# A change to a kernel

A Trainium2 kernel in raw Bass. Each change is traced through the code before it is run; then its result is given, and at the end why.

## The kernel

This version passes the check below. Parts that the changes do not touch are left out, as marked.

~~~python
from contextlib import ExitStack
import concourse.bass as bass
from concourse import mybir
from concourse.alu_op_type import AluOpType as ALU
def adaln_attention_ffn_kernel(
    nc: bass.Bass,
    x: bass.AP,
    cond_index: bass.AP,
    label_index: bass.AP,
    w_cond: bass.AP,
    w_qkv: bass.AP,
    w_dense: bass.AP,
# ... lines 13 to 20 left out
):
    f32, f16, i32 = mybir.dt.float32, mybir.dt.float16, mybir.dt.int32
    ACT = mybir.ActivationFunctionType
    AX = mybir.AxisListType
    RED = bass.bass_isa.ReduceOp
    P = 128
    B, S, E = x.shape
    NCOND = w_cond.shape[0]
    NLAB, _, R = lora_a.shape
    HEADS, KV, D = 32, 8, 128
    G = HEADS // KV
    NC = E // P
    TOK = B * S
    TILES = TOK // P
    TB = P // S
    BB = 8
    BT = BB * S
    BTILES = BT // P
    BLOCKS = B // BB
    WT = G + 2 + NC
# ... lines 41 to 45 left out
    EVAC = 2.0 ** -24
# ... lines 47 to 51 left out
    with ctx:
        def sb(name, shape, dt=f32):
            return ctx.enter_context(nc.sbuf_tensor(name, shape, dt))
        def pb(name, shape, dt=f32):
# ... lines 56 to 60 left out
        CL = sb("CL", [P, NC, TOK], f16)
        WN = [sb(f"WN{p}", [P, WT, E]) for p in range(2)]
# ... lines 63 to 70 left out
        PT = sb("PT", [P, BB, P], f16)
# ... lines 72 to 82 left out
        M = sb("M", [P, NC, E])
        LA = sb("LA", [P, NC, NLAB, R])
        LB = sb("LB", [P, E])
        bias = sb("bias", [P, E])
        onehot = sb("onehot", [P, TILES, NLAB])
        xtab = sb("xtab", [P, 4, TILES])
        unscale = sb("unscale", [P, 2, TILES])
        fsum = sb("fsum", [P, 16])
        wts = [sb(f"wts{p}", [P, WT]) for p in range(2)]
        label = sb("label", [P, TILES, TB], i32)
        cidx = sb("cidx", [P, 1], i32)
        xmaxs = sb("xmaxs", [P, 10])
        wmaxs = sb("wmaxs", [P, WT // 2])
# ... lines 96 to 99 left out
        wbase_n = chf[:, 0:NC * E].rearrange("p (c e) -> p c e", c=NC)
        wffn_f = chf[:, NC * E:2 * NC * E].rearrange("p (c e) -> p c e", c=NC)
        wffn_t = chf[:, 2 * NC * E:3 * NC * E].rearrange("p (c e) -> p c e", c=NC)
        wffn_q = chf[:, 3 * NC * E:4 * NC * E].bitcast(i32).rearrange("p (c e) -> p c e", c=NC)
        clf = CL[:, :, :].rearrange("p c t -> p (c t)").bitcast(f32)
        lorab_n = clf[:, 0:NC * R].rearrange("p (c r) -> p c r", c=NC)
        lorab_4 = clf[:, 512:512 + NC * P].rearrange("p (c j r) -> p c j r", c=NC, j=4)
        wcond_n = clf[:, 256:384]
# ... lines 108 to 137 stand in the diff
        pT = pb("pT", [P, 512])
        pA = [pb(f"pA{n}", [P, 512]) for n in range(2)]
        pD = pb("pD", [P, 512])
        pC = [pS, pT, *pA]
        pW = [pQ[1], pKV, pD, pQ[0]]
        pT16 = pT[:, :].bitcast(f16)
        names = """ffnw_in small_in la_in cond_in gath_in gath_out bd_in wn_in v_stacked
            pool_turn chain ffn_ready ffn_t ffn_tc m_done m_copied
            xmax_ready bounds_ready cscale_ready c_done c_hi c_lo onehot_ready
            stage_full w_t w_hi w_lo wscale_ready escale_ready wmax_part wmax_ready wmax_all xmax_all
            k_done q_done v_done s_done t_done a_done d_done
            k_hi k_lo q_hi q_lo v_hi v_lo pt_copied a_hi a_lo s_read s_sub exp_done p_full p_hi p_lo x2_done
            x2_max x2_scaled f_max f_all lb4_ready f_scaled m_hi m_lo xs_ready xb_ready xt_t xt_hi xt_lo y_done
            low_done low_full low_hi low_lo low_t lowt_copied yb_done yb_read ot_ready""".split()
        s = {n: sem(n) for n in names}
        XPARTS = 8
        x_in = [sem(f"x_in{n}") for n in range(XPARTS)]
        out_done = [sem(f"out_done{m}") for m in range(2)]
        FREE, FREE_DMA = 1, 16
        def half_of(par, r, h):
            if isinstance(r, int):
                return WH[par][:, r, h, :, :]
            return WH[par][:, bass.ds(r, 1), h, :, :].rearrange("p o c d -> p (o c) d")
        def two_heads(q, n):
            return q[:, :, 2 * n:2 * n + 2, :].rearrange("p b g t -> p b (g t)")
        def tile_of(x, n):
            return x[:, bass.ds(n, 1), :].rearrange("p o e -> p (o e)")
# ... lines 165 to 171 stand in the diff
                    rest(blk + base, par, blk, None)
                with eng.Fori(PREP_AT, BLOCKS) as blk:
                    rest(blk + base, par, blk, (blk + (pair * (2 * WT) + (par + 1) * WT - PREP_AT),
                                                pair * 2 + (par + 2)))
                first(base + BLOCKS, 1 - par, pair)
            begin()
            with eng.Fori(0, KV // 2 - 1) as pair:
# ... lines 179 to 184 stand in the diff
            def call(f, n, m):
                if f is not None:
                    f(n, m)
            start()
            call(here, 0, 0)
            call(last, 0, 0)
            with eng.Fori(0, TILES // 2 - 1) as pair:
                for k in range(2):
                    n = pair * 2 + (k + 1)
                    call(ahead, n + 1, k)
                    call(before, n - 1, k)
# ... lines 196 to 198 left out
            call(before, TILES - 2, 0)
            call(here, TILES - 1, 1)
            call(after, TILES - 2, 0)
            call(last, TILES - 1, 1)
            call(before, TILES - 1, 1)
            call(after, TILES - 1, 1)
        @block.sync
        def _(sp):
            sp.nop().then_inc(s["v_stacked"], FREE_DMA)
            for m in range(2):
                sp.nop().then_inc(out_done[m], FREE_DMA)
# ... lines 210 to 212 left out
            def load_weights(par, kv):
                q = w_qkv[bass.ds(kv * (G * D), G * D), :] if not isinstance(kv, int) else w_qkv[kv * G * D:(kv + 1) * G * D, :]
                k = w_qkv[bass.ds(kv * D + HEADS * D, D), :]
                v = w_qkv[bass.ds(kv * D + (HEADS + KV) * D, D), :]
                d = w_dense[:, bass.ds(kv * (G * D), G * D)]
                sp.dma_start(WN[par][:, 0:G, :], q.rearrange("(g p) e -> p g e", p=P)).then_inc(s["wn_in"], 16)
                sp.dma_start(WN[par][:, KT, :], k).then_inc(s["wn_in"], 16)
                sp.dma_start(WN[par][:, VT, :], v).then_inc(s["wn_in"], 16)
                sp.dma_start(WN[par][:, DT:WT, :], d.rearrange("(c p) e -> p c e", p=P)).then_inc(s["wn_in"], 16)
            def load_x(parts):
# ... lines 223 to 238 stand in the diff
                    sp.wait_ge(s["a_done"], (i - 1) * 2 + 2)
                for a in range(TB):
                    for j in range(4):
                        sp.dma_start(VST[j * S:(j + 1) * S, a::TB, :],
                                     VHL[a * S:(a + 1) * S, :, j // 2, :]).then_inc(s["v_stacked"], 16)
            def begin():
                stack_values(0)
                sp.wait_ge(s["c_lo"], TILES)
                load_weights(1, 1)
            def first(i, par, pair):
                stack_values(i)
                if not isinstance(pair, int):
                    kv = pair * 2 + (2 if par == 1 else 3)
                    sp.wait_ge(s["x2_done"], i * 2 + FREE)
                    load_weights(1 - par, kv)
            def rest(i, par, blk, prep):
                stack_values(i)
            steps(sp, begin, first, rest)
            with sp.Fori(0, TILES // 2) as pair:
                for n in range(2):
                    sp.wait_ge(s["ot_ready"], pair * 2 + n + 1 + FREE)
                    sp.dma_start(out_t[pair * 2 + n, :, :], OT[n]).then_inc(out_done[n], 16)
            for m in range(2):
                sp.wait_ge(out_done[m], 16 * TILES // 2 + FREE_DMA)
        @block.gpsimd
        def _(pool):
            pool.dma_start(cidx[:, :], cond_index.rearrange("(b o) -> b o", o=1)).then_inc(s["cond_in"], 16)
            turns = [0]
            def turn(ins):
                turns[0] += 1
                ins.then_inc(s["pool_turn"], 1)
                pool.wait_ge(s["pool_turn"], turns[0])
            turn(pool.memset(ident[:, :], 0.0))
            turn(pool.affine_select(out=ident[:, :], in_=ident[:, :], compare_op=ALU.not_equal, fill=1.0, base=0,
# ... lines 273 to 283 stand in the diff
                turn(pool.affine_select(out=m, in_=m, compare_op=ALU.is_ge, fill=1.0, base=0,
                                        pattern=[[-1, S]], channel_multiplier=1))
            turn(pool.tensor_scalar(mask[:, :], mask[:, :], MASKED, None, ALU.mult))
            assert turns[0] == POOL_TURNS
            def stage_tile(par, r, n):
# ... lines 289 to 294 stand in the diff
            pool.wait_ge(s["xmax_ready"], 1)
            pool.partition_all_reduce(bounds[:, 0:2], xmaxs[:, 8:10], P, RED.absmax).then_inc(s["xmax_all"], 1)
            pool.wait_ge(s["xmax_all"], 1)
            pool.wait_ge(s["f_max"], 3)
            pool.partition_all_reduce(fsum[:, 3:6], fsum[:, 0:3], P, RED.absmax).then_inc(s["f_all"], 1)
            pool.wait_ge(s["f_all"], 1)
            for kv in range(KV - 1):
# ... lines 302 to 305 left out
                with pool.Fori(0, WT) as r:
                    stage_tile((kv + 1) % 2, r, (kv + 1) * WT + r)
            pool.wait_ge(s["x2_done"], 2 * KV * BLOCKS + FREE)
            for n in range(2):
                pool.tensor_tensor(XB[n], X2[:, n, :], bias[:, :], ALU.add).then_inc(s["xb_ready"], 1)
            with pool.Fori(1, TILES // 2) as pair:
                for m in range(2):
                    n = pair * 2 + m
# ... lines 314 to 316 left out
        def _(act):
# ... lines 318 to 322 left out
            for c in range(NC):
                act.dma_start(LA[:, c, :, :], lora_a[:, c * P:(c + 1) * P, :].rearrange("l p r -> p l r")).then_inc(s["la_in"], 16)
            act.dma_start(bias[:, :], ffn_bias.rearrange("(o n) -> o n", o=1).to_broadcast([P, E])).then_inc(s["la_in"], 16)
            for c in range(NC):
                act.wait_ge(s["ffn_t"], c + 1)
                act.activation(wffn_t[:, :, c * P:(c + 1) * P], chunks(pQ[c % 2][:, :]), ACT.Copy).then_inc(s["ffn_tc"], 1)
            def weight_hi(par, r, n):
                act.wait_ge(s["w_t"], n + 1)
                act.activation(half_of(par, r, 0), chunks(pKV[:, :]), ACT.Copy,
                               scale=wts[par][:, bass.ds(r, 1)]).then_inc(s["w_hi"], 1)
            for c in range(NC):
                act.wait_ge(s["m_done"], c + 1)
                act.activation(M[:, c, :], pC[c][:, :], ACT.Copy).then_inc(s["m_copied"], 1)
            act.wait_ge(s["m_done"], NC + 1)
            act.activation(LB[:, :], pQ[0][:, :], ACT.Copy, scale=0.5).then_inc(s["m_copied"], 1)
            act.wait_ge(s["wscale_ready"], 1)
            for r in range(WT):
                act.wait_ge(s["w_t"], r + 1)
                act.activation(half_of(0, r, 0), chunks(pW[r % 4][:, :]), ACT.Copy,
                               scale=wts[0][:, r:r + 1]).then_inc(s["w_hi"], 1)
            act.wait_ge(s["cscale_ready"], 1)
            with act.Fori(0, TILES // 4) as four:
                for m in range(4):
                    n = four * 4 + m
                    act.wait_ge(s["c_done"], n + 1)
                    act.activation(CH[:, :, bass.ds(n * P, P)], chunks(pC[m][:, :]), ACT.Copy,
                                   scale=bounds[:, 6:7]).then_inc(s["c_hi"], 1)
            def values(i):
                act.wait_ge(s["v_done"], i + 1)
                act.wait_ge(s["v_stacked"], i * (16 * VDMAS) + FREE_DMA)
                act.activation(VHL[:, :, 0, :], pKV[:, 0:BTILES * D].rearrange("p (n d) -> p n d", n=BTILES),
                               ACT.Copy, scale=EVAC).then_inc(s["v_hi"], 1)
            def keys(i):
                act.wait_ge(s["k_done"], i + 1)
                act.activation(KHL[:, :, 0, :], pD[:, 0:BT].rearrange("p (b t) -> p b t", b=BB), ACT.Copy,
                               scale=EVAC).then_inc(s["k_hi"], 1)
            def queries(i, n):
                act.wait_ge(s["q_done"], i * 2 + (n + 1))
                act.activation(two_heads(QH, n), pQ[n][:, :].rearrange("p (b n) -> p b n", b=BB),
# ... lines 362 to 369 stand in the diff
                    act.activation(AH[:, :, n * P:(n + 1) * P], pA[n][:, :].rearrange("p (g n) -> p g n", g=G),
                                   ACT.Copy).then_inc(s["a_hi"], 1)
            def softmax(i, par):
                act.wait_ge(s["s_sub"], i + 1)
                act.activation(S2[:, :, :], S1[:, :, :], ACT.Exp, scale=wsc[par][:, 9:10]).then_inc(s["exp_done"], 1)
                act.wait_ge(s["p_full"], i + 1)
                act.activation(PST[:, :, 0::2, :], PR[:, :, :].unsqueeze(2).to_broadcast([P, BB, 2, S]),
                               ACT.Copy).then_inc(s["p_hi"], 1)
            def step(i, par, blk, prep):
                values(i)
                keys(i)
                queries(i, 0)
                if not isinstance(i, int) or i > 0:
                    attend(i - 1)
                    attended(i - 1)
                queries(i, 1)
                if prep is not None:
# ... lines 387 to 395 stand in the diff
            def transposed(n, m):
# ... lines 397 to 411 stand in the diff
            def low_rank(n, m):
                act.wait_ge(s["low_full"], n + 1)
                act.activation(LOWS[m][:, 0::2, :], LOWF[m].unsqueeze(1).to_broadcast([P, 2, R]),
                               ACT.Copy).then_inc(s["low_hi"], 1)
            def low_rank_t(n, m):
                act.wait_ge(s["low_t"], n + 1)
                act.activation(LOWT[m], pT16[:, 0:P], ACT.Copy).then_inc(s["lowt_copied"], 1)
            tail(act, start, scaled, low_rank_t, low_rank, None)
        @block.vector
        def _(dve):
            def chained(instructions, base):
                n = 0
                for ins in instructions:
                    n += 1
                    ins.then_inc(s["chain"], 1)
                    dve.wait_ge(s["chain"], base + n)
                return n
            def powers(src, power, inverse):
                yield dve.tensor_scalar(power, src, 1e-30, 2.0, ALU.max, ALU.mult)
# ... lines 431 to 437 left out
            def head_max(par, n):
                dve.wait_ge(s["wmax_part"], n)
                dve.tensor_reduce(wsc[par][:, 6:7], wmaxs[:, 0:DT // 2], AX.X, ALU.max).then_inc(s["wmax_ready"], 1)
                dve.tensor_reduce(wsc[par][:, 7:8], wmaxs[:, DT // 2:WT // 2], AX.X, ALU.max).then_inc(s["wmax_ready"], 1)
            def tile_scales(par):
                sc = wsc[par]
                yield from powers(sc[:, 0:2], sc[:, 2:4], sc[:, 4:6])
                for k, (lo, hi) in enumerate(((0, DT), (DT, WT))):
                    ins = dve.tensor_scalar(wts[par][:, lo:hi], sc[:, 4 + k:5 + k].to_broadcast([P, hi - lo]),
                                            SPLIT, None, ALU.mult)
                    yield ins
            def stage_scales(par):
                sc = wsc[par]
                yield dve.tensor_scalar(sc[:, 8:9], sc[:, 2:3], bounds[:, 4:5], E / SPLIT, ALU.mult, ALU.mult)
                yield dve.scalar_tensor_tensor(sc[:, 9:10], sc[:, 8:9], float(D) ** -0.5, sc[:, 8:9],
                                               ALU.mult, ALU.mult)
                yield dve.tensor_scalar(sc[:, 10:11], sc[:, 3:4], sc[:, 8:9], 1.0 / SPLIT, ALU.mult, ALU.mult)
            for name in "v_lo q_lo x2_done a_lo s_read w_lo yb_read ot_ready".split():
                dve.nop().then_inc(s[name], FREE)
            dve.wait_ge(s["ffnw_in"], 48)
            dve.wait_ge(s["small_in"], 64)
            dve.tensor_scalar(wffn_f, wffn_q, fsc[:, 1:2], fsc[:, 0:1], ALU.subtract, ALU.mult).then_inc(s["ffn_ready"], 1)
            dve.tensor_copy(lorab_4, lorab_n.unsqueeze(2).to_broadcast([P, NC, 4, R])).then_inc(s["lb4_ready"], 1)
            dve.tensor_reduce(xmaxs[:, 9:10], wcond_n, AX.X, ALU.max, apply_absolute_value=True).then_inc(s["chain"], 1)
            for l in range(NLAB):
                for a in range(TB):
                    dve.tensor_scalar(onehot[a * S:(a + 1) * S, :, l], label[a * S:(a + 1) * S, :, a], float(l), EVAC,
                                      ALU.is_equal, ALU.mult).then_inc(s["onehot_ready"], 1)
            def weight_lo(par, r, n):
                dve.wait_ge(s["w_hi"], n + 1)
                dve.scalar_tensor_tensor(half_of(par, r, 1), chunks(pKV[:, :]), wts[par][:, bass.ds(r, 1)],
                                         half_of(par, r, 0), ALU.mult, ALU.subtract).then_inc(s["w_lo"], 1)
            def x_max(n):
                dve.wait_ge(x_in[n], 16)
# ... lines 472 to 495 stand in the diff
                yield from powers(bounds[:, 0:2], bounds[:, 2:4], xmaxs[:, 0:2])
# ... lines 497 to 519 stand in the diff
            def values(i):
                dve.wait_ge(s["v_hi"], i + 1)
                low(VHL[:, :, 1, :], pKV[:, 0:BTILES * D].rearrange("p (n d) -> p n d", n=BTILES),
                    VHL[:, :, 0, :], "v_lo")
            def keys(i):
                dve.wait_ge(s["k_hi"], i + 1)
                low(KHL[:, :, 1, :], pD[:, 0:BT].rearrange("p (b t) -> p b t", b=BB), KHL[:, :, 0, :], "k_lo")
            def queries(i, n):
                dve.wait_ge(s["q_hi"], i * 2 + (n + 1))
                low(two_heads(QL, n), pQ[n][:, :].rearrange("p (b n) -> p b n", b=BB), two_heads(QH, n), "q_lo")
            def attended(i):
                for n in range(2):
                    dve.wait_ge(s["a_hi"], i * 2 + (n + 1))
                    low(AL[:, :, n * P:(n + 1) * P], pA[n][:, :].rearrange("p (g n) -> p g n", g=G),
                        AH[:, :, n * P:(n + 1) * P], "a_lo", 1.0)
            def spread(row):
                return row.unsqueeze(2).to_broadcast([P, BB, S])
            def scores(i, base):
                dve.wait_ge(s["s_done"], i + 1)
                sc = pS[:, :].rearrange("p (b h t) -> p b h t", b=BB, h=2)
                chained([dve.tensor_tensor(S1[:, :, :], sc[:, :, 0, :],
# ... lines 541 to 544 left out
                dve.tensor_tensor(S1[:, :, :], S2[:, :, :], spread(smax[:, :]), ALU.subtract).then_inc(s["s_sub"], 1)
            def probabilities(i, base):
                dve.wait_ge(s["exp_done"], i + 1)
                chained([dve.tensor_reduce(ssum[:, :], S2[:, :, :], AX.X, ALU.add)], base)
                chained([dve.reciprocal(srec[:, :], ssum[:, :])], base + 1)
                dve.tensor_tensor(PR[:, :, :], S2[:, :, :], spread(srec[:, :]), ALU.mult).then_inc(s["p_full"], 1)
                dve.wait_ge(s["p_hi"], i + 1)
                dve.tensor_tensor(PST[:, :, 1::2, :], PR[:, :, :].unsqueeze(2).to_broadcast([P, BB, 2, S]),
                                  PST[:, :, 0::2, :], ALU.subtract).then_inc(s["p_lo"], 1)
            def update(i, par, tile, n):
                dve.wait_ge(s["d_done"], i * 2 + (n + 1))
                t = X2[:, bass.ds(tile, 1), :].rearrange("p o e -> p (o e)")
                dve.scalar_tensor_tensor(t, [pD, pT][n][:, :], wsc[par][:, 10:11], t, ALU.mult, ALU.add
                                         ).then_inc(s["x2_done"], 1)
                if par == 1:
                    dve.wait_ge(s["x2_done"], i * 2 + (n + 1) + FREE)
                    dve.tensor_reduce(xtab[:, 0, bass.ds(tile, 1)], t, AX.X, ALU.max, apply_absolute_value=True
                                      ).then_inc(s["x2_max"], 1)
            PER = 4
            def step(i, par, before, blk, prep, tile, head, loads=None):
                base = i * PER + (head + used)
                values(i)
                keys(i)
# ... lines 568 to 574 stand in the diff
                    update(i - 1, before, tile, 0)
                scores(i, base)
                if before is not None:
                    update(i - 1, before, tile + 1, 1)
                probabilities(i, base + 2)
                if loads is not None:
                    dve.wait_ge(s["wn_in"], loads)
                    max_pair(1 - par, blk - 1)
            last_tile = (BLOCKS - 1) * BTILES
            dve.wait_ge(s["pool_turn"], POOL_TURNS)
            def head_steps(pair, par):
                start = pair * (2 * BLOCKS) + par * BLOCKS
                prep = pair * (2 * WT) + ((par + 1) * WT - PREP_AT)
                head = pair * (2 * per_head) + par * per_head
                with dve.Fori(1, PREP_AT) as blk:
                    step(blk + start, par, par, blk, None, (blk - 1) * BTILES, head, pair * 128 + (par + 2) * 64)
                head_max(1 - par, (pair * WT + (par + 2) * (WT // 2)))
                dve.wait_ge(s["wmax_all"], pair * 2 + (par + 2))
                base = (start + PREP_AT) * PER + (head + used)
                chained(tile_scales(1 - par), base)
                chained(stage_scales(1 - par), base + n_tiles)
                dve.tensor_copy(wsc[1 - par][:, 11:12], wts[1 - par][:, 0:1]).then_inc(s["wscale_ready"], 1)
                with dve.Fori(PREP_AT, BLOCKS) as blk:
                    step(blk + start, par, par, blk, blk + prep, (blk - 1) * BTILES, head + per_head)
                step(start + BLOCKS, 1 - par, par, 0, None, last_tile, head + per_head)
            step(0, 0, None, 0, None, None, 0)
            with dve.Fori(0, KV // 2 - 1) as pair:
                head_steps(pair, 0)
                head_steps(pair, 1)
            head_steps(KV // 2 - 1, 0)
            def folded_scales():
                yield from powers(fsum[:, 3:6], fsum[:, 6:9], fsum[:, 9:12])
                yield dve.tensor_scalar(fsum[:, 12:15], fsum[:, 9:12], SPLIT, None, ALU.mult)
                yield dve.tensor_tensor(fsum[:, 15:16], fsum[:, 7:8], fsum[:, 8:9], ALU.mult)
            def row_scales(lo, hi):
                yield from powers(*(xtab[:, k, lo:hi] for k in range(3)))
                yield dve.tensor_scalar(xtab[:, 3, lo:hi], xtab[:, 2, lo:hi], SPLIT, None, ALU.mult)
            def unscales():
                yield dve.tensor_scalar(unscale[:, 0, :], xtab[:, 1, :], fsum[:, 6:7], SPLIT ** -2, ALU.mult, ALU.mult)
                yield dve.tensor_scalar(unscale[:, 1, :], xtab[:, 1, :], fsum[:, 15:16], SPLIT ** -3 / EVAC,
                                        ALU.mult, ALU.mult)
# ... lines 616 to 630 stand in the diff
            dve.wait_ge(s["m_hi"], 3)
            dve.scalar_tensor_tensor(LAHL[:, 1, :, :], LA[:, :, :, :].rearrange("p c l r -> p c (l r)"), fsum[:, 13:14],
                                     LAHL[:, 0, :, :], ALU.mult, ALU.subtract).then_inc(s["m_lo"], 1)
# ... lines 634 to 645 stand in the diff
            done += chained(row_scales(last_tile, TILES), done)
            done += chained(unscales(), done)
            dve.nop().then_inc(s["x2_scaled"], 1)
            def low_rank(n, m):
                dve.wait_ge(s["low_done"], n + 1)
                which = onehot[:, bass.ds(n, 1), :].rearrange("p o l -> p (o l)").unsqueeze(2).to_broadcast([P, NLAB, R])
                chained([dve.tensor_tensor(LOWM, (pS, pKV)[m][:, 0:NLAB * R].rearrange("p (l r) -> p l r", l=NLAB),
                                           which, ALU.mult)], n + done)
                dve.tensor_reduce(LOWF[m], LOWM.rearrange("p l r -> p r l"), AX.X, ALU.add).then_inc(s["low_full"], 1)
                dve.wait_ge(s["low_hi"], n + 1)
                dve.tensor_tensor(LOWS[m][:, 1::2, :], LOWF[m].unsqueeze(1).to_broadcast([P, 2, R]),
                                  LOWS[m][:, 0::2, :], ALU.subtract).then_inc(s["low_lo"], 1)
            def output(n, m):
# ... lines 659 to 661 left out
                dve.scalar_tensor_tensor(OT[m], pD[:, :], unscale[:, 1, bass.ds(n, 1)], XB[m], ALU.mult, ALU.add
# ... lines 663 to 665 left out
                dve.scalar_tensor_tensor(OT[m], pA[m][:, :], unscale[:, 0, bass.ds(n, 1)], OT[m], ALU.mult, ALU.add
# ... lines 667 to 669 left out
        def _(pe):
# ... lines 671 to 692 left out
            for r in range(WT):
                if r == 3:
                    pe.wait_ge(s["m_copied"], NC + 1)
                if r >= 4:
                    pe.wait_ge(s["w_lo"], r - 3 + FREE)
# ... lines 698 to 700 left out
            def weight_tile(n, i):
                pe.wait_ge(s["stage_full"], n - WT + 1)
# ... lines 703 to 706 left out
            pe.wait_ge(s["bd_in"], 16 * TB)
            for n in range(XPARTS):
                pe.wait_ge(x_in[n], 16)
            for n in range(TILES):
                if n >= 4:
                    pe.wait_ge(s["c_lo"], n - 3)
# ... lines 713 to 727 left out
            def query(i, par, blk, g):
# ... lines 729 to 735 left out
                if g % 2:
                    last.then_inc(s["q_done"], 1)
            def transposes(i):
                pe.wait_ge(s["p_lo"], i + 1)
                pe.wait_ge(s["x2_done"], i * 2 + FREE)
                for b in range(BB):
                    last = nc.tensor.transpose(pT16[:, b * P:(b + 1) * P],
                                               PST[:, b, :, :].rearrange("p h t -> p (h t)"), ident16[:, :])
                last.then_inc(s["t_done"], 1)
            def values(i, par, blk, tiles_done):
                pe.wait_ge(s["v_lo"], i + FREE)
                if tiles_done is not None:
                    pe.wait_ge(s["w_lo"], tiles_done + FREE)
                for n in range(BTILES):
                    for c in range(NC):
                        for h, w in HL:
                            last = mm(pKV[:, n * D:(n + 1) * D], half(h, c, blk * BT + n * P, P),
                                      WH[par][:, VT, w, c, :],
                                      start=(c == 0 and w + h == 0), stop=(c == NC - 1 and h == 1))
# ... lines 755 to 763 stand in the diff
                    if b % TB == TB - 1:
                        last.then_inc(s["a_done"], 1)
            def scores(i):
                pe.wait_ge(s["k_lo"], i + 1)
                pe.wait_ge(s["q_lo"], i * 2 + 2 + FREE)
                pe.wait_ge(s["s_read"], i + FREE)
                for b in range(BB):
# ... lines 771 to 775 left out
            def dense(i, par, n):
                if n == 0 and not (isinstance(i, int) and i == KV * BLOCKS - 1):
                    pe.wait_ge(s["k_lo"], i + 2)
                pe.wait_ge(s["a_lo"], i * 2 + (n + 1) + FREE)
                for g in range(G):
                    for a, w in HL:
                        last = mm([pD, pT][n][:, :], (AH, AL)[a][:, g, n * P:(n + 1) * P],
                                  WH[par][:, DT:WT, w, g, :],
                                  start=(g == 0 and a + w == 0), stop=(g == G - 1 and a == 1))
# ... lines 785 to 790 stand in the diff
                if before is not None:
                    transposes(i - 1)
                query(i, par, blk, 2)
                if before is not None:
                    attend(i - 1)
                query(i, par, blk, 3)
                if prep is not None:
                    weight_tile(prep[0], i)
                if before is not None:
                    dense(i - 1, before, 0)
                scores(i)
                if before is not None:
                    dense(i - 1, before, 1)
            def first(i, par, pair):
                pe.wait_ge(s["w_lo"], pair * (2 * WT) + (3 - par) * WT + FREE if par == 0
# ... lines 806 to 827 stand in the diff
                nc.tensor.transpose(pT16[:, 0:P], LOWS[m].rearrange("p h t -> p (h t)"), ident16[:, :]
                                    ).then_inc(s["low_t"], 1)
            def low_products(n, m):
                pe.wait_ge(s["m_lo"], 3)
                pe.wait_ge(s["xt_lo"], n + 1)
                if not isinstance(n, int) or n >= 2:
                    pe.wait_ge(s["low_full"], n)
                for c in range(NC):
                    for h, w in HL:
                        last = mm((pS, pKV)[m][:, 0:NLAB * R], XTHL[m][:, h, c, :], LAHL[:, w, c, :],
                                  start=(c == 0 and w + h == 0), stop=(c == NC - 1 and h == 1))
                last.then_inc(s["low_done"], 1)
            def full_products(n, m):
                if not isinstance(n, int) or n >= 2:
                    pe.wait_ge(s["ot_ready"], n - 1 + FREE)
                for c in range(NC):
                    for h, w in HL:
                        last = mm(pA[m][:, :], XTHL[m][:, h, c, :], MHL[:, w, c, :],
                                  start=(c == 0 and w + h == 0), stop=(c == NC - 1 and h == 1))
                last.then_inc(s["y_done"], 1)
            def low_product(n, m):
                pe.wait_ge(s["lowt_copied"], n + 1)
                pe.wait_ge(s["yb_read"], n + FREE)
                mm(pD[:, :], LOWT[m], BST, start=True, stop=True).then_inc(s["yb_done"], 1)
# ... lines 852 to 854 left out
def kernel(**inputs):
# ... lines 856 to 864 left out
    shape = inputs["x"].shape
# ... lines 866 to 869 left out
~~~

## The check

Each version is built for the chip and then run in the instruction-level simulator with its race detector on. The run must end, and the outputs must be finite and agree with the reference within bounds. A version can fail by a data race, a semaphore race, a deadlock, NaN or inf, wrong values, a read of memory that it has not written, or a refusal by the build. The simulator fills memory that was never written with NaN and refuses most reads of bytes that still belong to an earlier tile.

## Change 1, to the kernel above

~~~diff
--- before.py
+++ after.py
@@ -108,30 +108,31 @@
         gath = clf[:, 2048:2048 + S * S]
         wn1 = WN[1][:, :, :].rearrange("p r e -> p (r e)")
         bd = wn1[:, 0:TILES * P].rearrange("p (n t) -> p n t", n=TILES)
-        at = [0]
-        def last(*shape, dt=f32):
+        at = {"c": 0, "w": 0}
+        room = {"c": clf, "w": WN[0][:, :, :].rearrange("p r e -> p (r e)")}
+        def last(*shape, dt=f32, where="c"):
             n = 1
             for k in shape:
                 n *= k
             words = n // 2 if dt == f16 else n
-            ap = clf[:, at[0]:at[0] + words]
-            at[0] += words
+            ap = room[where][:, at[where]:at[where] + words]
+            at[where] += words
             ap = ap.bitcast(f16) if dt == f16 else ap
             if len(shape) == 3:
                 ap = ap.rearrange("p (h c e) -> p h c e", h=shape[0], c=shape[1])
             return ap.rearrange("p (c e) -> p c e", c=shape[0]) if len(shape) == 2 else ap
-        MHL = last(2, NC, E, dt=f16)
-        LAHL = last(2, NC, NLAB * R, dt=f16)
-        BST = last(E, dt=f16)
-        XS = [last(E) for _ in range(2)]
-        XTHL = [last(2, NC, P, dt=f16) for _ in range(2)]
+        MHL = last(2, NC, E, dt=f16, where="w")
+        LAHL = last(2, NC, NLAB * R, dt=f16, where="w")
+        BST = last(E, dt=f16, where="w")
+        XS = [last(E, where="w") for _ in range(2)]
+        XTHL = [last(2, NC, P, dt=f16, where="w") for _ in range(2)]
         XB = [last(E) for _ in range(2)]
         OT = [last(E) for _ in range(2)]
         LOWM = last(NLAB, R)
         LOWF = [last(R) for _ in range(2)]
         LOWS = [last(4, R, dt=f16) for _ in range(2)]
         LOWT = [last(P, dt=f16) for _ in range(2)]
-        assert at[0] <= NC * TOK // 2
+        assert at["c"] <= NC * TOK // 2 and at["w"] <= WT * E
         pQ = [pb(f"pQ{n}", [P, 512]) for n in range(2)]
         pKV = pb("pKV", [P, 512])
         pS = pb("pS", [P, 512])
@@ -165,7 +166,7 @@
         def chunks(ap):
             return ap.rearrange("p (c d) -> p c d", c=NC)
         block = ctx.enter_context(nc.Block())
-        def steps(eng, begin, first, rest):
+        def steps(eng, begin, first, rest, before_last=None):
             def head(pair, par):
                 base = pair * (2 * BLOCKS) + par * BLOCKS
                 with eng.Fori(1, PREP_AT) as blk:
@@ -179,6 +180,8 @@
                 head(pair, 0)
                 head(pair, 1)
             head(KV // 2 - 1, 0)
+            if before_last is not None:
+                before_last()
             with eng.Fori(1, BLOCKS) as blk:
                 rest(blk + (KV - 1) * BLOCKS, 1, blk, None)
         def tail(eng, start, ahead, before, here, after, last=None):
@@ -223,16 +226,17 @@
                 for n in parts:
                     part = slice(n * TILES // XPARTS, (n + 1) * TILES // XPARTS)
                     sp.dma_start(X2[:, part, :], x_t[:, part, :]).then_inc(x_in[n], 16)
-            load_x(range(2))
+            load_x(range(1))
+            load_weights(0, 0)
             sp.wait_ge(s["gath_in"], 16)
             sp.dma_start(gathered, gath).then_inc(s["gath_out"], 16)
-            load_weights(0, 0)
+            load_x(range(1, 3))
             sp.wait_ge(s["gath_out"], 16)
             sp.wait_ge(s["pool_turn"], IDENTS_TURN + 1)
             src = gathered.rearrange("(n a) (c d) -> a c n d", a=TB, c=S)
             for a in range(TB):
                 sp.dma_start(bd[a * S:(a + 1) * S, :, a * S:(a + 1) * S], src[a]).then_inc(s["bd_in"], 16)
-            load_x(range(2, XPARTS))
+            load_x(range(3, XPARTS))
             def stack_values(i):
                 sp.wait_ge(s["v_lo"], i + 1 + FREE)
                 if not isinstance(i, int) or i > 0:
@@ -273,11 +277,10 @@
                                     pattern=[[-1, P]], channel_multiplier=1))
             turn(pool.tensor_copy(ident16[:, :], ident[:, :]))
             assert turns[0] == IDENTS_TURN
-            turn(pool.memset(wn1, 0.0))
             pool.wait_ge(s["cond_in"], 16)
             pool.indirect_dma_start(gath, None, w_cond.rearrange("n c d -> n (c d)"),
                                     bass.IndirectOffsetOnAxis(ap=cidx[:, 0:1], axis=0)).then_inc(s["gath_in"], 16)
-            pool.wait_ge(s["gath_in"], 16)
+            turn(pool.memset(wn1, 0.0))
             turn(pool.memset(mask[:, :], 0.0))
             for q in range(4):
                 m = mask[q * S:(q + 1) * S, :]
@@ -289,6 +292,7 @@
                 pool.wait_ge(s["w_t"], n)
                 src = WN[par][:, bass.ds(r, 1), :].rearrange("p o e -> p (o e)")
                 pool.tensor_copy(ST[:, :], src).then_inc(s["stage_full"], 1)
+            pool.wait_ge(s["gath_in"], 16)
             pool.wait_ge(s["wmax_ready"], 2)
             pool.partition_all_reduce(wsc[0][:, 0:2], wsc[0][:, 6:8], P, RED.absmax).then_inc(s["wmax_all"], 1)
             pool.wait_ge(s["wmax_all"], 1)
@@ -362,8 +366,10 @@
                                ACT.Copy, scale=EVAC).then_inc(s["q_hi"], 1)
             def attend(i):
                 act.wait_ge(s["t_done"], i + 1)
-                act.activation(PT[:, :, :], pT16[:, :].rearrange("p (b t) -> p b t", b=BB), ACT.Copy
-                               ).then_inc(s["pt_copied"], 1)
+                for n in range(2):
+                    half_b = slice(n * TB, (n + 1) * TB)
+                    act.activation(PT[:, half_b, :], pT16[:, n * TB * P:(n + 1) * TB * P].rearrange(
+                        "p (b t) -> p b t", b=TB), ACT.Copy).then_inc(s["pt_copied"], 1)
             def attended(i):
                 for n in range(2):
                     act.wait_ge(s["a_done"], i * 2 + (n + 1))
@@ -387,9 +393,13 @@
                     act.wait_ge(s["wscale_ready"], prep[1])
                     weight_hi(1 - par, blk - PREP_AT, prep[0])
                 softmax(i, par)
-            steps(act, lambda: step(0, 0, 0, None), lambda i, par, pair: step(i, par, 0, None), step)
-            attend(KV * BLOCKS - 1)
-            attended(KV * BLOCKS - 1)
+            def folded_hi():
+                act.wait_ge(s["f_scaled"], 1)
+                act.activation(MHL[:, 0, :, :], M[:, :, :], ACT.Copy, scale=fsum[:, 12:13]).then_inc(s["m_hi"], 1)
+                act.activation(LAHL[:, 0, :, :], LA[:, :, :, :].rearrange("p c l r -> p c (l r)"), ACT.Copy,
+                               scale=fsum[:, 13:14]).then_inc(s["m_hi"], 1)
+                act.activation(BST, LB[:, :], ACT.Copy, scale=fsum[:, 14:15]).then_inc(s["m_hi"], 1)
+            steps(act, lambda: step(0, 0, 0, None), lambda i, par, pair: step(i, par, 0, None), step, folded_hi)
             def scale_rows(n, m, scaled):
                 act.wait_ge(s["x2_scaled"], scaled)
                 act.activation(XS[m], tile_of(X2, n), ACT.Copy, scale=xtab[:, 3, bass.ds(n, 1)]).then_inc(s["xs_ready"], 1)
@@ -397,15 +407,12 @@
                 act.wait_ge(s["xt_t"], n + 1)
                 act.activation(XTHL[m][:, 0, :, :], chunks(pQ[m][:, :]), ACT.Copy).then_inc(s["xt_hi"], 1)
             def start():
-                act.wait_ge(s["f_scaled"], 1)
-                act.activation(MHL[:, 0, :, :], M[:, :, :], ACT.Copy, scale=fsum[:, 12:13]).then_inc(s["m_hi"], 1)
                 for n in range(2):
                     scale_rows(n, n, 1)
-                act.activation(LAHL[:, 0, :, :], LA[:, :, :, :].rearrange("p c l r -> p c (l r)"), ACT.Copy,
-                               scale=fsum[:, 13:14]).then_inc(s["m_hi"], 1)
-                act.activation(BST, LB[:, :], ACT.Copy, scale=fsum[:, 14:15]).then_inc(s["m_hi"], 1)
                 for n in range(2):
                     transposed(n, n)
+                attend(KV * BLOCKS - 1)
+                attended(KV * BLOCKS - 1)
             def scaled(n, m):
                 scale_rows(n, m, 2)
                 transposed(n, m)
@@ -472,24 +479,27 @@
                 part = slice(n * TILES // XPARTS, (n + 1) * TILES // XPARTS)
                 dve.tensor_reduce(xmaxs[:, n:n + 1], X2[:, part, :].rearrange("p n e -> p (n e)"),
                                   AX.X, ALU.max, apply_absolute_value=True).then_inc(s["chain"], 1)
+            def first_weight_lo(r):
+                dve.wait_ge(s["w_hi"], r + 1)
+                dve.scalar_tensor_tensor(half_of(0, r, 1), chunks(pW[r % 4][:, :]), wts[0][:, r:r + 1],
+                                         half_of(0, r, 0), ALU.mult, ALU.subtract).then_inc(s["w_lo"], 1)
             x_max(0)
-            x_max(1)
             dve.wait_ge(s["wn_in"], 64)
             for k in range(WT // 2):
                 max_pair(0, k)
             head_max(0, WT // 2)
-            x_max(2)
+            x_max(1)
             dve.wait_ge(s["wmax_all"], 1)
-            n_tiles = chained(tile_scales(0), 4)
+            n_tiles = chained(tile_scales(0), 3)
             dve.tensor_copy(wsc[0][:, 11:12], wts[0][:, 0:1]).then_inc(s["wscale_ready"], 1)
-            for n in range(3, XPARTS - 1):
+            for n in range(2, XPARTS - 2):
                 x_max(n)
-            for r in range(WT):
-                dve.wait_ge(s["w_hi"], r + 1)
-                dve.scalar_tensor_tensor(half_of(0, r, 1), chunks(pW[r % 4][:, :]), wts[0][:, r:r + 1],
-                                         half_of(0, r, 0), ALU.mult, ALU.subtract).then_inc(s["w_lo"], 1)
-                if r == WT // 2:
-                    x_max(XPARTS - 1)
+            for r in range(0, 3):
+                first_weight_lo(r)
+            x_max(XPARTS - 2)
+            for r in range(3, 6):
+                first_weight_lo(r)
+            x_max(XPARTS - 1)
             dve.wait_ge(s["chain"], n_tiles + 9)
             dve.tensor_reduce(xmaxs[:, 8:9], xmaxs[:, 0:8], AX.X, ALU.max).then_inc(s["xmax_ready"], 1)
             def c_scale():
@@ -497,23 +507,28 @@
                 yield dve.tensor_scalar(bounds[:, 4:5], bounds[:, 2:3], bounds[:, 3:4], float(S), ALU.mult, ALU.mult)
                 yield dve.tensor_scalar(bounds[:, 5:6].bitcast(i32), bounds[:, 4:5].bitcast(i32), -1.0,
                                         float(254 << 23), ALU.mult, ALU.add)
+            for r in range(6, 8):
+                first_weight_lo(r)
             dve.wait_ge(s["xmax_all"], 1)
             n_c = chained(c_scale(), n_tiles + 9)
             dve.tensor_scalar(bounds[:, 6:7], bounds[:, 5:6], SPLIT, None, ALU.mult).then_inc(s["cscale_ready"], 1)
             n_stage = chained(stage_scales(0), n_tiles + 9 + n_c)
             dve.wait_ge(s["cscale_ready"], 1)
             used, per_head = n_tiles + 9 + n_c + n_stage, n_tiles + n_stage
+            for r in range(8, WT):
+                first_weight_lo(r)
             with dve.Fori(0, TILES // 4) as four:
                 for m in range(4):
                     n = four * 4 + m
                     dve.wait_ge(s["c_hi"], n + 1)
                     dve.scalar_tensor_tensor(CL[:, :, bass.ds(n * P, P)], chunks(pC[m][:, :]), bounds[:, 6:7],
                                              CH[:, :, bass.ds(n * P, P)], ALU.mult, ALU.subtract).then_inc(s["c_lo"], 1)
-            dve.wait_ge(s["la_in"], 16 * (NC + 1))
-            dve.wait_ge(s["m_copied"], NC + 1)
-            for n, part in enumerate((M[:, :, :].rearrange("p c e -> p (c e)"),
-                                      LA[:, :, :, :].rearrange("p c l r -> p (c l r)"), LB[:, :])):
-                dve.tensor_reduce(fsum[:, n:n + 1], part, AX.X, ALU.max, apply_absolute_value=True
+            folded = (M[:, :, :].rearrange("p c e -> p (c e)"), LA[:, :, :, :].rearrange("p c l r -> p (c l r)"),
+                      LB[:, :])
+            def folded_max(n):
+                dve.wait_ge(s["la_in"], 16 * (NC + 1))
+                dve.wait_ge(s["m_copied"], NC + 1)
+                dve.tensor_reduce(fsum[:, n:n + 1], folded[n], AX.X, ALU.max, apply_absolute_value=True
                                   ).then_inc(s["f_max"], 1)
             def low(out, psum, high, done, scale=EVAC):
                 dve.scalar_tensor_tensor(out, psum, scale, high, ALU.mult, ALU.subtract).then_inc(s[done], 1)
@@ -568,7 +583,12 @@
                 queries(i, 0)
                 if before is not None:
                     attended(i - 1)
+                else:
+                    folded_max(0)
                 queries(i, 1)
+                if before is None:
+                    folded_max(1)
+                    folded_max(2)
                 if prep is not None:
                     weight_lo(1 - par, blk - PREP_AT, prep)
                 if before is not None:
@@ -616,15 +636,8 @@
             before_last = (KV - 1) * (BLOCKS * PER + per_head) + PER + used
             dve.wait_ge(s["f_all"], 1)
             n_f = chained(folded_scales(), before_last)
-            with dve.Fori(1, BLOCKS) as blk:
-                step(blk + (KV - 1) * BLOCKS, 1, 1, blk, None, (blk - 1) * BTILES, (KV - 1) * per_head + n_f)
-            done = KV * BLOCKS * PER + (KV - 1) * per_head + n_f + used
-            dve.wait_ge(s["x2_max"], KV * BLOCKS - BTILES)
-            done += chained(row_scales(0, last_tile), done)
-            dve.wait_ge(s["q_done"], 2 * KV * BLOCKS)
+            dve.wait_ge(s["d_done"], 2 * (KV - 1) * BLOCKS)
             dve.nop().then_inc(s["f_scaled"], 1)
-            dve.nop().then_inc(s["x2_scaled"], 1)
-            attended(KV * BLOCKS - 1)
             dve.wait_ge(s["m_hi"], 1)
             dve.scalar_tensor_tensor(MHL[:, 1, :, :], M[:, :, :], fsum[:, 12:13], MHL[:, 0, :, :],
                                      ALU.mult, ALU.subtract).then_inc(s["m_lo"], 1)
@@ -634,12 +647,20 @@
             half_p = slice(P // 2, P)
             dve.scalar_tensor_tensor(BST[half_p, :], LB[half_p, :], fsum[half_p, 14:15], BST[half_p, :],
                                      ALU.mult, ALU.subtract).then_inc(s["m_lo"], 1)
+            with dve.Fori(1, BLOCKS) as blk:
+                step(blk + (KV - 1) * BLOCKS, 1, 1, blk, None, (blk - 1) * BTILES, (KV - 1) * per_head + n_f)
+            done = KV * BLOCKS * PER + (KV - 1) * per_head + n_f + used
+            dve.wait_ge(s["x2_max"], KV * BLOCKS - BTILES)
+            done += chained(row_scales(0, last_tile), done)
+            dve.wait_ge(s["q_done"], 2 * KV * BLOCKS)
+            dve.nop().then_inc(s["x2_scaled"], 1)
             def scaled(n, m):
                 dve.wait_ge(s["xt_hi"], n + 1)
                 dve.tensor_tensor(XTHL[m][:, 1, :, :], chunks(pQ[m][:, :]), XTHL[m][:, 0, :, :],
                                   ALU.subtract).then_inc(s["xt_lo"], 1)
             for n in range(2):
                 scaled(n, n)
+            attended(KV * BLOCKS - 1)
             for n in range(BTILES):
                 update(KV * BLOCKS - 1, 1, last_tile + n, n)
             dve.wait_ge(s["x2_max"], KV * BLOCKS)
@@ -755,9 +776,10 @@
                 last.then_inc(s["v_done"], 1)
             def attend(i):
                 pe.wait_ge(s["v_stacked"], (i + 1) * (16 * VDMAS) + FREE_DMA)
-                pe.wait_ge(s["pt_copied"], i + 1)
                 pe.wait_ge(s["a_lo"], i * 2 + FREE)
                 for b in range(BB):
+                    if b % TB == 0:
+                        pe.wait_ge(s["pt_copied"], i * 2 + (b // TB + 1))
                     last = mm(pA[b // TB][:, :].rearrange("p (g b t) -> p b g t", g=G, b=TB)[:, b % TB, :, :],
                               VST[:, b, :], PT[:, b, :].rearrange("p (g t) -> p g t", g=G),
                               start=True, stop=True)
@@ -785,6 +807,8 @@
                 last.then_inc(s["d_done"], 1)
             def step(i, par, before, blk, prep):
                 values(i, par, blk, None if prep is None else prep[0])
+                if before is None:
+                    pe.wait_ge(s["c_lo"], TILES)
                 keys(i, par, blk)
                 query(i, par, blk, 0)
                 query(i, par, blk, 1)
@@ -806,22 +830,22 @@
                            else pair * (2 * WT) + 2 * WT + FREE)
                 step(i, par, 1 - par, 0, None)
             def begin():
-                pe.wait_ge(s["c_lo"], TILES)
+                pe.wait_ge(s["c_lo"], BTILES)
                 pe.wait_ge(s["w_lo"], WT + FREE)
                 step(0, 0, None, 0, None)
             steps(pe, begin, first, lambda i, par, blk, prep: step(i, par, par, blk, prep))
             end = KV * BLOCKS - 1
-            transposes(end)
-            attend(end)
             def scaled(n, m):
                 pe.wait_ge(s["xs_ready"], n + 1)
                 for c in range(NC):
                     last = nc.tensor.transpose(pQ[m][:, c * P:(c + 1) * P], XS[m][:, c * P:(c + 1) * P], ident[:, :])
                 last.then_inc(s["xt_t"], 1)
             def start():
-                dense(end, 1, 0)
                 scaled(0, 0)
                 scaled(1, 1)
+                transposes(end)
+                attend(end)
+                dense(end, 1, 0)
                 dense(end, 1, 1)
             def low_rank_t(n, m):
                 pe.wait_ge(s["low_lo"], n + 1)
~~~

### Trace

1. Hunks in diff order.
- `last` gets two rooms: "c" (CL) and "w" (WN[0]). MHL, LAHL, BST, XS and XTHL move to WN[0]; the assert gains a second condition.
- `steps` gains `before_last`, called before the last head's `Fori`.
- SP: weights of head 0 are loaded after x part 0; parts 1-2 follow `gathered`.
- Pool: the gather starts before `memset(wn1)`; the `gath_in` wait moves down.
- ACT `attend`: two half copies of PT, so `pt_copied` rises by 2 per step. PE `attend` waits per half.
- ACT: `folded_hi` runs before the last head's `Fori`; `attend`/`attended` of the last step move into `start()`, and PE `start` is reordered to match.
- DVE: `x_max` and `first_weight_lo` are interleaved; chain base goes from 4 to 3; `folded_max` moves into step 0; m_lo work moves before the last loop; `attended(end)` moves after `scaled`.
- PE: `begin` waits `c_lo` BTILES, with the TILES wait placed before `keys`.

2. Sizes. `OT`, `XB` and `pD[:, :]` meet elementwise, so E = 512 and NC = 4; WT = 4+2+4 = 10; R = 32, from the `lorab_4` view. Room "w" is 10*512 = 5120 words. MHL takes 2048, BST 256, XS 1024, XTHL 2*512 = 1024, LAHL 128*NLAB: 4352 + 128*NLAB. The assert holds up to NLAB = 6. NLAB is `lora_a.shape[0]`, which is not printed; the old assert allowed up to 9 in CL with 8192 words. Nothing printed shows an overflow, so this stays a residual doubt. The overall SBUF allocation is unchanged. The f16 bitcast of an f32 slice follows the pattern of `clf`.

3. Does anything still use WN[0] when MHL is written? SP `first(i, par, pair)` loads `load_weights(1 - par, kv)`: for par 1, kv = 2, 4, 6 into WN[0]; for par 0, kv = 3, 5, 7 into WN[1]; with integer pair 3 nothing is loaded. The last content of WN[0] is head 6, staged in pair 2. Its readers include Pool's `tensor_copy` into ST, DVE's `max_pair` and, through `WH[0]`, PE's matmuls of head 6. The copy raises `stage_full`, on which PE waits before its weight transposes; PE issues dense of head 6 later. DVE waits `d_done >= 2*(KV-1)*BLOCKS` before `f_scaled`, and `folded_hi` waits `f_scaled`. DVE's `max_pair` reads were awaited by `head_max` through `wmax_part`. All readers of WN[0] precede the write. During head 7 only WH[1] and CH/CL are read.

4. Can `folded_hi` and DVE wait on each other? DVE reaches `f_scaled` after `head_steps(3, 0)`, whose last step is i = 112 (BLOCKS = 16). Its `update(111, .., 1)` already waited `d_done >= 224`, the same number as the new wait. DVE in step 112 needs ACT's `exp_done` and `p_hi`, which ACT gives in step 112, before `folded_hi`. DVE then waits `m_hi` 1 and 3, raised by ACT with no further wait. `f_all` needs `f_max` 3, now raised in DVE step 0. Pool blocks there before its staging loop, yet step 0 has prep None and uses no stage; head 0's later weight tiles get `stage_full` afterwards. No cycle.

5. Are `folded_max` operands ready, and called once? `before is None` holds only in `step(0, 0, None, ...)`, so there are three increments. Each call waits `la_in` and `m_copied`. M, LA and LB have their own tensors, and nothing printed rewrites them.

6. Chain counts. Before `tile_scales`: wcond 1, `x_max(0)`, `x_max(1)` = 3, matching base 3. Afterwards parts 2..5, then 6, then 7 give six more: n_tiles + 9, the number waited before `xmax_ready`. Later bases keep `used`. All increments come from DVE, and the Trainium skill says its queue is strict FIFO, so no other producer can satisfy a chain wait.

7. Interleaved `first_weight_lo`: PE tile r >= 4 waits `w_lo` r - 3 + FREE. DVE stops after r = 2 for x part 6, after r = 5 for part 7, after r = 7 for `xmax_all`. Those x parts depend on SP, which waits only `gath_out` and the memset turn. Pool's `xmax_all` needs `xmax_ready`, raised before r = 6. r = 8 and 9 follow `cscale_ready`, which DVE itself raises; ACT waits for it after its own ten copies. r runs 0..2, 3..5, 6..7, 8..9: ten in all. This closes.

8. Gather and memset. The gather writes `gath` in CL words 2048 onward; the memset writes WN[1]. SP waits `gath_in` 16 before reading gath, and `pool_turn >= IDENTS_TURN + 1` before writing bd; that turn is still the wn1 memset. DVE's `lorab_4` stays within words 512..1023. `load_weights(0, 0)` targets WN[0], untouched by these.

9. PT halves. Step i leaves `pt_copied` at 2i+2; PE waits i*2+1 at b = 0 and i*2+2 at b = 4, with TB = 4. For i = 0: 1 and 2; for i = 100: 201 and 202; for i = 127: 255 and 256. Could ACT overwrite PT while PE reads it for the previous step? `t_done` i+1 follows `attend(i-1)` on PE, and the Trainium skill states that matmuls complete in program order. Next `transposes` overwrites pT only after PE passed both waits. While ACT reads the second half of pT, PE writes pA, another bank.

10. PE `begin` with `c_lo >= 2`. The c loop already waited n - 3 = 28 at n = 31. `values(0)` reads tokens 0..255, tiles 0 and 1 of CH/CL, and writes pKV; pC consists of pS, pT, pA0, pA1, so the outstanding reads are in other banks. pKV's weight readers ended under `w_lo` WT + FREE. `keys` comes after `c_lo` TILES.

11. Tail. ACT issues both XS rows, then both `transposed`, then attend(127) and attended(127). PE issues scaled 0, 1, transposes, attend, dense 0, dense 1. DVE issues `x2_scaled`, scaled 0, 1, attended, updates. Orders agree. pQ reuse: `xs_ready` follows `x2_scaled`, after DVE's last `q_lo`. `transposes(127)` waits `x2_done` 254 + FREE, already given in DVE's step 127. Dense 0 writes pD after the k_lo wait in `scores`. `full_products` touches pA only after dense 1 waited the last `a_lo`. XB, OT and LOW* in CL are written only after the end of the queries: XB waits the final `x2_done`, which follows PE's last dense.

12. Forecast: no ordering fault was found. The riskiest new access is MHL over WN[0] during head 7, closed by `dve.wait_ge(s["d_done"], 2 * (KV - 1) * BLOCKS)` before `f_scaled`. The remaining doubt is the unprinted NLAB against the "w" assert. A pass is expected.

Verdict before the run: it passes the check (chance of passing: 82 in 100).

### Result

The version failed with a data race.

~~~text
RaceCondition: Serialization hazard (Pool instruction with Q7 core 2 reading SBUF partitions 32-47 then Pool instruction with Q7 core 0 reading SBUF partitions 32-47): the earlier instruction completes at semaphore $104 >= 16 and engine Pool has only waited for $104 >= 0 when the current instruction issues; two Q7 cores both reading, or both writing, the same 16 SBUF partitions at the same time can corrupt data and hang the Pool engine (seen on trn2 hardware). Make the Pool engine wait for the earlier instruction's completion before it issues the current one.
Earlier instruction:
I-537 :  PL DMACopy out=[dt.float32@CL_set+2048:[[8192, 128], [1, 1024]]] in=[dt.float32@in_L0_cond_weights_set:[[1024, 16], [1, 1024]], dt.int32@cidx_set:[[1, 128], [1, 1]], R[Pool_last_index_535]] queue=qPoolDynamic mode=Copy oob_is_err=True cce_op=AluOpType.bypass single_packet=False ant_dge_precooked=False  update:S[gath_in]+=16
Current instruction:
I-546 :  PL TensorScalarAffineSelect out=[dt.float32@mask_set+1024:[[32, 32], [1, 32]]] in=[R[Pool_val_1065353216_547], dt.float32@mask_set+1024:[[32, 32], [1, 32]]] base=0 pattern=[[-1, 32]] channel_multiplier=1 compare_op=AluOpType.is_ge fill_value=nan  update:S[pool_turn]++1
~~~

## Trying a fix

The earlier instruction, I-537, is the gather into `gath`; it reads `cidx` over 128 partitions, so Q7 core 2 takes partitions 32-47. The current one, I-546, is `affine_select` on `mask[q * S:(q + 1) * S, :]`: offset 1024 with rows of 32 is partition 32, hence q = 1. Cores count from the operand's start partition, so core 0 takes 32-47. Pool has waited for 0 of the gather's 16, because the change moved `pool.wait_ge(s["gath_in"], 16)` below the mask work; `pool_turn` orders only the other Pool instructions. The repair must complete the gather before the shifted slices begin. The two memsets start at partition 0, where the cores line up, so the wait belongs before the `q` loop, leaving `memset(wn1)` overlapped with the gather. The lower wait then becomes redundant.

~~~diff
--- before.py
+++ after.py
@@ -283,4 +283,5 @@
             turn(pool.memset(wn1, 0.0))
             turn(pool.memset(mask[:, :], 0.0))
+            pool.wait_ge(s["gath_in"], 16)
             for q in range(4):
                 m = mask[q * S:(q + 1) * S, :]
@@ -293,5 +294,4 @@
                 src = WN[par][:, bass.ds(r, 1), :].rearrange("p o e -> p (o e)")
                 pool.tensor_copy(ST[:, :], src).then_inc(s["stage_full"], 1)
-            pool.wait_ge(s["gath_in"], 16)
             pool.wait_ge(s["wmax_ready"], 2)
             pool.partition_all_reduce(wsc[0][:, 0:2], wsc[0][:, 6:8], P, RED.absmax).then_inc(s["wmax_all"], 1)
~~~

All four mask slices, and every later Pool instruction, now follow the gather's full 16. The gather needs only `cond_in`, already awaited, so the moved wait adds no cycle; turn counts stay the same, and SP's `IDENTS_TURN + 1` still names `memset(wn1)`. The risk is a fault hidden by this early stop: MHL over `WN[0]`, the halves of `PT`, the reordered tail, or the unprinted NLAB. Recounting these waits shows none, so a pass is likely. Chance of passing: 85 in 100.

The patched version passed the check.

The run confirms that waiting for the gather before the four mask selects removes the reported overlap, and that nothing behind it fails this check; the patched version was not run on a chip. The patch cures the fault. It gives up only the gather's overlap with the mask selects and the final mask `tensor_scalar`; both memsets may still overlap it. Dropping the later wait was not run alone.

## Why change 1 failed

The deciding rule is the message's: two Q7 cores must not both read, or both write, the same 16 partitions at once, even when their buffers differ. Cores are counted from the operand's start partition, so a `mask` slice that starts above partition 0 pairs cores with other partitions than `cidx` does. Before the change, the `gath_in` wait right after the gather kept these selects apart from it. This kernel on a chip: not run.

The trace in hindsight. Step 8 went wrong. It compared only bytes: CL words 2048 onward, WN[1], `lorab_4`, WN[0]. It checked SP's wait on `gath_in`, but not what Pool itself issues between the gather and its moved wait. Step 1 had noted that "the `gath_in` wait moves down", yet no step asked what the old place protected, and no step visited `turn(pool.affine_select(out=m, in_=m, ...))` on `mask[q * S:(q + 1) * S, :]`.

Step 12 carried the gap on when it stated that no ordering fault was found. The start partition of the selects moves with q, which shifts the core-to-partition map for q = 1, 2 and 3. The Trainium skill's GPSIMD page also warns that consecutive Pool instructions are no barrier between Q7 cores.

The room sums of step 2, the chain counts of step 6 and the PT counts of step 9 hold on a recount. The residual doubt about NLAB was not what failed: the patched version keeps the same rooms and passed. Two smaller slips did not decide the result. Step 3 says that only WH[1] and CH/CL are read during head 7, but `dense(i - 1, before, 0)` in that head's first step still reads WH[0]. Step 7 says that SP waits only `gath_out` and the memset turn, but SP also waits `gath_in` before x parts 6 and 7.

To carry over. When a Pool wait on an earlier Pool instruction moves later or goes away, list every Pool instruction that can now overlap the earlier one. Compare which Q7 core reads and which core writes each group of 16 partitions, counting cores from each operand's start partition, even where the buffers differ.
